# Weight preparation: later ramp loads for the second and third head groups, and part of the head centring moved from the Scalar to the Vector engine

A Trainium2 kernel in raw Bass, reviewed for correctness before it was run.

## The reference

~~~python
import numpy as np
import jax
import jax.numpy as jnp
def _softmax(x, axis=-1):
    return jax.nn.softmax(x, axis=axis)
def _gelu(x):
    return jax.nn.gelu(x, approximate=True)
def _silu(x):
    return jax.nn.silu(x)
def _sigmoid(x):
    return jax.nn.sigmoid(x)
def _layernorm(x, axis=-1, eps=1e-05):
    m = jnp.mean(x, axis=axis, keepdims=True)
    v = jnp.var(x, axis=axis, keepdims=True)
    return (x - m) / jnp.sqrt(v + eps)
def _scatter_add(tgt, idx, src, axis=0):
    return tgt.at[idx].add(src)
def _segment_sum(src, seg, n):
    return jax.ops.segment_sum(src, seg, n)
kernel_name = 'mk_flamingo_gated_d1_seqx_r4_f1fa02'
def setup_inputs(seed: int=0):
    np.random.seed(seed)
    _w = jnp.asarray
    def _rec_inputs():
        import jax
        import jax.numpy as jnp
        _rk = jax.random.key(seed)
        x = -4.161e-06 + 1 * jax.random.normal(jax.random.fold_in(_rk, 1), (4, 512, 512), jnp.float32)
        _lenS = 512 - jax.random.randint(jax.random.fold_in(_rk, 7), (4,), 0, max(1, 512 // 4) + 1, jnp.int32)
        _lenS2 = 512 - jax.random.randint(jax.random.fold_in(_rk, 8), (4,), 0, max(1, 512 // 4) + 1, jnp.int32)
        _ctx_2048P = jax.random.normal(jax.random.fold_in(_rk, 11), (4, 16, 512), jnp.float32)
        _ctx_2048c = jax.random.dirichlet(jax.random.fold_in(_rk, 511), 0.3 * jnp.ones((16,), jnp.float32), (4, 512))
        _ctx_2048t = jnp.einsum('bsk,bkd->bsd', _ctx_2048c, _ctx_2048P)
        _ctx_2048t = _ctx_2048t * jax.lax.rsqrt(jnp.mean(jnp.square(_ctx_2048t)) + 1e-12) * 0.953939
        ctx_2048 = -0.000192764 + 0.999654 * (_ctx_2048t + 0.3 * jax.random.normal(jax.random.fold_in(_rk, 611), (4, 512, 512), jnp.float32))
        _g = jax.random.normal(jax.random.fold_in(_rk, 9001), (2, 1), jnp.float32)
        _g = jnp.sign(_g) * jnp.maximum(jnp.abs(_g), 1.0) + (_g == 0) * 1.0
        g_xattn = _g[0]
        g_ffn = _g[1]
        return (x, ctx_2048, g_xattn, g_ffn)
    x, ctx_2048, g_xattn, g_ffn = _rec_inputs()
    def _L0_xattn_setup():
        import jax, jax.numpy as jnp
        import numpy as np
        FP8_MAX = 448.0
        EPS = 1e-05
        def _fp8_roundtrip(x):
            return x.astype(jnp.float8_e4m3fn).astype(jnp.float32)
        def _div_clamp_fp8(x, scale):
            y = jnp.clip(x.astype(jnp.float32) / scale, -FP8_MAX, FP8_MAX)
            y = y.astype(jnp.bfloat16).astype(jnp.float32)
            return _fp8_roundtrip(y)
        def _ln(x, w, b):
            mu = jnp.mean(x, axis=-1, keepdims=True)
            var = jnp.mean(jnp.square(x - mu), axis=-1, keepdims=True)
            return (x - mu) * jax.lax.rsqrt(var + EPS) * w + b
        def _fp8_linear_pertensor(x, wq, w_scale, in_scale):
            xq = _div_clamp_fp8(x, in_scale)
            return jnp.einsum('bsi,oi->bso', xq * in_scale, wq) * w_scale
        def _gqa(q, k, v):
            scale = 1.0 / np.sqrt(q.shape[-1])
            scores = jnp.einsum('bsghd,btgd->bghst', q, k) * scale
            p = jax.nn.softmax(scores, axis=-1)
            return jnp.einsum('bghst,btgd->bsghd', p, v)
        key = jax.random.key(seed)
        ks = jax.random.split(key, 8)
        B, S, SC, H, NH, G, D = (2, 512, 128, 512, 16, 8, 128)
        def qw(k, out_f, in_f):
            w = jax.random.normal(k, (out_f, in_f), jnp.float32) * 0.02
            sc = jnp.max(jnp.abs(w)) / FP8_MAX
            return (_fp8_roundtrip(w / sc), sc.astype(jnp.float32))
        wq, wq_s = qw(ks[0], NH * D, H)
        wqx, wqx_s = qw(ks[1], NH * D, H)
        wk, wk_s = qw(ks[2], G * D, H)
        wv, wv_s = qw(ks[3], G * D, H)
        wproj, wp_s = qw(ks[4], H, 2 * NH * D)
        return {'hidden_states': jax.random.normal(ks[5], (B, S, H), jnp.float32), 'cond': jax.random.normal(ks[6], (B, SC, H), jnp.float32), 'ln_w': jnp.ones((H,), jnp.float32), 'ln_b': jnp.zeros((H,), jnp.float32), 'wq': wq, 'wq_scale': wq_s, 'q_in_scale': jnp.full((H,), 0.05, jnp.float32), 'wqx': wqx, 'wqx_scale': wqx_s, 'qx_in_scale': jnp.full((H,), 0.05, jnp.float32), 'wk': wk, 'wk_scale': wk_s, 'k_in_scale': jnp.full((H,), 0.05, jnp.float32), 'wv': wv, 'wv_scale': wv_s, 'v_in_scale': jnp.full((H,), 0.05, jnp.float32), 'w_kv_x': jax.random.normal(ks[7], (2 * G * D, H), jnp.float32) * 0.02, 'qln_w': jnp.ones((D,), jnp.float32), 'qln_b': jnp.zeros((D,), jnp.float32), 'kln_w': jnp.ones((D,), jnp.float32), 'kln_b': jnp.zeros((D,), jnp.float32), 'qxln_w': jnp.ones((D,), jnp.float32), 'qxln_b': jnp.zeros((D,), jnp.float32), 'kxln_w': jnp.ones((D,), jnp.float32), 'kxln_b': jnp.zeros((D,), jnp.float32), 'wproj': wproj, 'proj_w_scale': wp_s, 'proj_in_scale': jnp.asarray(0.05, jnp.float32), 'proj_smooth': jnp.full((2 * NH * D,), 0.05, jnp.float32)}
    _L0_xattn_all = _L0_xattn_setup()
    _L0_xattn_in = {k: v for k, v in _L0_xattn_all.items() if k in ('ln_w', 'ln_b', 'wq', 'wq_scale', 'q_in_scale', 'wqx', 'wqx_scale', 'qx_in_scale', 'wk', 'wk_scale', 'k_in_scale', 'wv', 'wv_scale', 'v_in_scale', 'w_kv_x', 'qln_w', 'qln_b', 'kln_w', 'kln_b', 'qxln_w', 'qxln_b', 'kxln_w', 'kxln_b', 'wproj', 'proj_w_scale', 'proj_in_scale', 'proj_smooth')}
    del _L0_xattn_all
    def _L0_ffn_setup():
        import jax, jax.numpy as jnp
        import numpy as np
        EPS = 1e-05
        def _quant_weight(w):
            scale = jnp.clip(jnp.mean(jnp.abs(w)), EPS, None)
            wq = jnp.clip(jnp.round(w / scale), -1.0, 1.0) * scale
            return w + jax.lax.stop_gradient(wq - w)
        def _quant_act(x):
            scale = 127.0 / jnp.clip(jnp.max(jnp.abs(x), axis=-1, keepdims=True), EPS, None)
            xq = jnp.clip(jnp.round(x * scale), -128.0, 127.0) / scale
            return x + jax.lax.stop_gradient(xq - x)
        def bitlinear(x, w):
            return jnp.einsum('btc,oc->bto', _quant_act(x), _quant_weight(w))
        key = jax.random.key(seed)
        k1, k2, k3 = jax.random.split(key, 3)
        B, T, C, F = (2, 1024, 512, 2048)
        x = jax.random.normal(k1, (B, T, C), dtype=jnp.float32)
        w_gate_up = jax.random.normal(k2, (2 * F, C), dtype=jnp.float32) * 0.02
        w_down = jax.random.normal(k3, (C, F), dtype=jnp.float32) * 0.02
        return {'x': x, 'w_gate_up': w_gate_up, 'w_down': w_down}
    _L0_ffn_all = _L0_ffn_setup()
    _L0_ffn_in = {k: v for k, v in _L0_ffn_all.items() if k in ('w_gate_up', 'w_down')}
    del _L0_ffn_all
    return {'x': x, 'ctx_2048': ctx_2048, 'g_xattn': g_xattn, 'g_ffn': g_ffn, 'L0_xattn_ln_w': _L0_xattn_in['ln_w'], 'L0_xattn_ln_b': _L0_xattn_in['ln_b'], 'L0_xattn_wq': _L0_xattn_in['wq'], 'L0_xattn_wq_scale': _L0_xattn_in['wq_scale'], 'L0_xattn_q_in_scale': _L0_xattn_in['q_in_scale'], 'L0_xattn_wqx': _L0_xattn_in['wqx'], 'L0_xattn_wqx_scale': _L0_xattn_in['wqx_scale'], 'L0_xattn_qx_in_scale': _L0_xattn_in['qx_in_scale'], 'L0_xattn_wk': _L0_xattn_in['wk'], 'L0_xattn_wk_scale': _L0_xattn_in['wk_scale'], 'L0_xattn_k_in_scale': _L0_xattn_in['k_in_scale'], 'L0_xattn_wv': _L0_xattn_in['wv'], 'L0_xattn_wv_scale': _L0_xattn_in['wv_scale'], 'L0_xattn_v_in_scale': _L0_xattn_in['v_in_scale'], 'L0_xattn_w_kv_x': _L0_xattn_in['w_kv_x'], 'L0_xattn_qln_w': _L0_xattn_in['qln_w'], 'L0_xattn_qln_b': _L0_xattn_in['qln_b'], 'L0_xattn_kln_w': _L0_xattn_in['kln_w'], 'L0_xattn_kln_b': _L0_xattn_in['kln_b'], 'L0_xattn_qxln_w': _L0_xattn_in['qxln_w'], 'L0_xattn_qxln_b': _L0_xattn_in['qxln_b'], 'L0_xattn_kxln_w': _L0_xattn_in['kxln_w'], 'L0_xattn_kxln_b': _L0_xattn_in['kxln_b'], 'L0_xattn_wproj': _L0_xattn_in['wproj'], 'L0_xattn_proj_w_scale': _L0_xattn_in['proj_w_scale'], 'L0_xattn_proj_in_scale': _L0_xattn_in['proj_in_scale'], 'L0_xattn_proj_smooth': _L0_xattn_in['proj_smooth'], 'L0_ffn_w_gate_up': _L0_ffn_in['w_gate_up'], 'L0_ffn_w_down': _L0_ffn_in['w_down']}
def reference(x, ctx_2048, g_xattn, g_ffn, L0_xattn_ln_w, L0_xattn_ln_b, L0_xattn_wq, L0_xattn_wq_scale, L0_xattn_q_in_scale, L0_xattn_wqx, L0_xattn_wqx_scale, L0_xattn_qx_in_scale, L0_xattn_wk, L0_xattn_wk_scale, L0_xattn_k_in_scale, L0_xattn_wv, L0_xattn_wv_scale, L0_xattn_v_in_scale, L0_xattn_w_kv_x, L0_xattn_qln_w, L0_xattn_qln_b, L0_xattn_kln_w, L0_xattn_kln_b, L0_xattn_qxln_w, L0_xattn_qxln_b, L0_xattn_kxln_w, L0_xattn_kxln_b, L0_xattn_wproj, L0_xattn_proj_w_scale, L0_xattn_proj_in_scale, L0_xattn_proj_smooth, L0_ffn_w_gate_up, L0_ffn_w_down):
    import jax
    import jax.numpy as jnp
    def _L0_xattn_ref(hidden_states, cond, ln_w, ln_b, wq, wq_scale, q_in_scale, wqx, wqx_scale, qx_in_scale, wk, wk_scale, k_in_scale, wv, wv_scale, v_in_scale, w_kv_x, qln_w, qln_b, kln_w, kln_b, qxln_w, qxln_b, kxln_w, kxln_b, wproj, proj_w_scale, proj_in_scale, proj_smooth):
        import jax, jax.numpy as jnp
        import numpy as np
        FP8_MAX = 448.0
        EPS = 1e-05
        def _fp8_roundtrip(x):
            return x.astype(jnp.float8_e4m3fn).astype(jnp.float32)
        def _div_clamp_fp8(x, scale):
            y = jnp.clip(x.astype(jnp.float32) / scale, -FP8_MAX, FP8_MAX)
            y = y.astype(jnp.bfloat16).astype(jnp.float32)
            return _fp8_roundtrip(y)
        def _ln(x, w, b):
            mu = jnp.mean(x, axis=-1, keepdims=True)
            var = jnp.mean(jnp.square(x - mu), axis=-1, keepdims=True)
            return (x - mu) * jax.lax.rsqrt(var + EPS) * w + b
        def _fp8_linear_pertensor(x, wq, w_scale, in_scale):
            xq = _div_clamp_fp8(x, in_scale)
            return jnp.einsum('bsi,oi->bso', xq * in_scale, wq) * w_scale
        def _gqa(q, k, v):
            scale = 1.0 / np.sqrt(q.shape[-1])
            scores = jnp.einsum('bsghd,btgd->bghst', q, k) * scale
            p = jax.nn.softmax(scores, axis=-1)
            return jnp.einsum('bghst,btgd->bsghd', p, v)
        b, s, _ = hidden_states.shape
        sc = cond.shape[1]
        d = qln_w.shape[0]
        nh = wq.shape[0] // d
        g = wk.shape[0] // d
        hpg = nh // g
        ln_out = _ln(hidden_states, ln_w, ln_b)
        q = _fp8_linear_pertensor(ln_out, wq, wq_scale, q_in_scale).reshape(b, s, g, hpg, d)
        q = _ln(q, qln_w, qln_b)
        k = _fp8_linear_pertensor(ln_out, wk, wk_scale, k_in_scale).reshape(b, s, g, d)
        k = _ln(k, kln_w, kln_b)
        v = _fp8_linear_pertensor(ln_out, wv, wv_scale, v_in_scale).reshape(b, s, g, d)
        core = _gqa(q, k, v).reshape(b, s, nh * d)
        qx = _fp8_linear_pertensor(ln_out, wqx, wqx_scale, qx_in_scale).reshape(b, s, g, hpg, d)
        qx = _ln(qx, qxln_w, qxln_b)
        kvx = jnp.einsum('bsi,oi->bso', cond, w_kv_x)
        kx, vx = jnp.split(kvx, 2, axis=-1)
        kx = _ln(kx.reshape(b, sc, g, d), kxln_w, kxln_b)
        vx = vx.reshape(b, sc, g, d)
        xout = _gqa(qx, kx, vx).reshape(b, s, nh * d)
        cat = jnp.concatenate([core, xout], axis=-1)
        catq = _div_clamp_fp8(cat, proj_smooth)
        return jnp.einsum('bsi,oi->bso', catq, wproj) * (proj_in_scale * proj_w_scale)
    def _L0_ffn_ref(x, w_gate_up, w_down):
        import jax, jax.numpy as jnp
        import numpy as np
        EPS = 1e-05
        def _quant_weight(w):
            scale = jnp.clip(jnp.mean(jnp.abs(w)), EPS, None)
            wq = jnp.clip(jnp.round(w / scale), -1.0, 1.0) * scale
            return w + jax.lax.stop_gradient(wq - w)
        def _quant_act(x):
            scale = 127.0 / jnp.clip(jnp.max(jnp.abs(x), axis=-1, keepdims=True), EPS, None)
            xq = jnp.clip(jnp.round(x * scale), -128.0, 127.0) / scale
            return x + jax.lax.stop_gradient(xq - x)
        def bitlinear(x, w):
            return jnp.einsum('btc,oc->bto', _quant_act(x), _quant_weight(w))
        h = bitlinear(x, w_gate_up)
        a, b = jnp.split(h, 2, axis=-1)
        h = jax.nn.silu(a) * b
        return bitlinear(h, w_down)
    x = x + jnp.tanh(g_xattn[0]) * _L0_xattn_ref(_layernorm(x, axis=-1), ctx_2048, L0_xattn_ln_w, L0_xattn_ln_b, L0_xattn_wq, L0_xattn_wq_scale, L0_xattn_q_in_scale, L0_xattn_wqx, L0_xattn_wqx_scale, L0_xattn_qx_in_scale, L0_xattn_wk, L0_xattn_wk_scale, L0_xattn_k_in_scale, L0_xattn_wv, L0_xattn_wv_scale, L0_xattn_v_in_scale, L0_xattn_w_kv_x, L0_xattn_qln_w, L0_xattn_qln_b, L0_xattn_kln_w, L0_xattn_kln_b, L0_xattn_qxln_w, L0_xattn_qxln_b, L0_xattn_kxln_w, L0_xattn_kxln_b, L0_xattn_wproj, L0_xattn_proj_w_scale, L0_xattn_proj_in_scale, L0_xattn_proj_smooth)
    x = x + jnp.tanh(g_ffn[0]) * _L0_ffn_ref(_layernorm(x, axis=-1), L0_ffn_w_gate_up, L0_ffn_w_down)
    return x
_drawn_inputs = setup_inputs
def setup_inputs(seed=0):
    import zlib
    import numpy as np
    out = dict(_drawn_inputs(seed))
    spreads = {'L0_xattn_ln_w': (1.0, 0.6),
     'L0_xattn_ln_b': (0.0, 0.1),
     'L0_xattn_q_in_scale': (0.05000000074505806, 0.6),
     'L0_xattn_qx_in_scale': (0.05000000074505806, 0.6),
     'L0_xattn_k_in_scale': (0.05000000074505806, 0.6),
     'L0_xattn_v_in_scale': (0.05000000074505806, 0.6),
     'L0_xattn_qln_w': (1.0, 0.6),
     'L0_xattn_qln_b': (0.0, 0.8),
     'L0_xattn_kln_w': (1.0, 0.6),
     'L0_xattn_kln_b': (0.0, 0.8),
     'L0_xattn_qxln_w': (1.0, 0.6),
     'L0_xattn_qxln_b': (0.0, 0.8),
     'L0_xattn_kxln_w': (1.0, 0.6),
     'L0_xattn_kxln_b': (0.0, 0.8),
     'L0_xattn_proj_smooth': (0.05000000074505806, 0.2)}
    factors = {}
    for name, (base, spread) in spreads.items():
        noise = np.random.default_rng([zlib.crc32(name.encode()), seed]).standard_normal(out[name].shape)
        drawn = base * np.exp(spread * noise) if base else spread * noise
        out[name] = jnp.asarray(drawn.astype(out[name].dtype))
    for name, factor in factors.items():
        out[name] = (out[name] * factor).astype(out[name].dtype)
    return out
~~~

## The kernel before

This version passed the check below.

Parts that the change does not touch are left out, as marked.

~~~python
from contextlib import ExitStack
import concourse.bass as bass
from concourse import mybir
ALU = mybir.AluOpType
ACT = mybir.ActivationFunctionType
AX = mybir.AxisListType.X
F32 = mybir.dt.float32
F16 = mybir.dt.float16
BF16 = mybir.dt.bfloat16
U16 = mybir.dt.uint16
RMAX = bass.bass_isa.ReduceOp.max
EPS = 1e-5
MAGIC = 12582912.0
NB, S, DM, D, NG = 4, 512, 512, 128, 8
NT = NB * 4
NIT = NB * NG
SLOTS = 16
NSLOT = NIT * SLOTS
NHC = NIT * 4
VSCALE = 2.0 ** -14
PSCALE = 2.0 ** 11
HEAD_VEC = [0, 0, 1, 1, 2, 3]
HEAD_ORDER = [0, 4, 1, 5, 2, 3]
RATIO_OF = [0, 0, 1, 1, 2, 3]
FIRST, PAST = -26, NSLOT + 20
PVLAG = 9
PVS = ((0,), (1, 2), (3,), ())
GEMM_AT = 9
TILES = ((0, 0), (0, 1), (1, 0), (1, 1), (2, 0), (2, 1), (3, 0), (3, 1))
HEADS_AT = (10, 12, 14, 16, 18, 22)
FACTORS_AT = 6
TILE_LOAD = (-8, -4, -3, -1, -13, -12)
RAMP_LOAD = (-27, -26, -25, -20, -20, -19)
W0_AT = -22
PREP = {"mean": 2, "near": 3, "far": 4, "hi": 5, "lo": 6}
KV_AT = {"spread": 3, "whole": 4, "fac": 5}
KV_PREP = {"part": 2, "mid": 6, "hi": 7, "lo": 8}
STORE_W = 10
POOL_HI = 2
ACT_NORM = 2 * 4
WG_AT, CAT_AT, X2_AT = (448, 490), (474, 498), 507
RAMP = -4
OUT_AT = {"clip": 17, "field": 18, "step": 19, "add": 20, "sub": (21, 23), "store": 26}
JOBS_FROM = 92
SCALE_AT = {"sum": 218, "whole": 228, "fac": 229}
FLAG_AT = {"sum": 366, "whole": 372, "fac": 373}
X_AT = {
    "load": (1, 2, 3, 4),
    "stats": (6, 8, 9, 10),
    "rstd": (10,),
    "norm": (13, 14, 15, 16),
    "turn": (19, 24, 35, 51),
    "ctx": (62, 63, 64, 65),
    "quant": tuple(28 + k * 19 // 10 for k in range(40)),
    "bound": (70, 72, 74, 76),
    "cxp": (82,),
    "cxs": (83,),
    "cxw": (84,),
    "cxf": (85,),
    "mid": (90, 92, 94, 96),
    "parts": (104, 104, 104, 104),
}
EARLY = (0, 8, 16, 24, 31)
SPLIT = (23, 29)
COLS = [(0, 256, 0), (256, 512, 1), (512, 640, 2), (640, 768, 3)]
def tiles_at(n, step=0):
    it, j = divmod(n - GEMM_AT + 2 * SLOTS, SLOTS)
    return [(it, *TILES[j // 2])] if j % 2 == step and 0 <= it < NIT else []
def heads_at(n):
    out = []
    for o in range(6):
        it, j = divmod(n - HEADS_AT[o] + SLOTS, SLOTS)
        if j == 0 and 0 <= it < NIT:
            out.append((it, o))
    return out
def place_of(it, t):
    return it * 6 + (t if it < 2 else (t + 2) % 6)
def load_slot(it, t):
    return RAMP_LOAD[t] if it == 1 else (it - 2) * SLOTS + TILE_LOAD[t]
def tiles_of(n, after):
    return [(it, t) for it in range(1, NG) for t in (4, 5, 0, 1, 2, 3) if load_slot(it, t) == n - after]
def prep_at(n, what):
    return [(it, t) for it, t in tiles_of(n, PREP[what]) if t < 4]
def kv_prep_at(n, what):
    return [(it, t) for it, t in tiles_of(n, KV_PREP[what]) if t >= 4]
def kv_at(n, what):
    return [it for it in range(1, NG) if n == load_slot(it, 4) + KV_AT[what]]
def x_steps(n, what):
    b, at = divmod(n, NG * SLOTS)
    if not 0 <= b < NB - 1:
        return []
    return [(b + 1, t) for t, when in enumerate(X_AT[what]) if when == at]
def out_at(n):
    hc, t = divmod(n - PVLAG, 4)
    return [hc] if 0 <= hc < NHC and t == 2 else []
def pairs_at(n, when):
    pair, j = divmod(n - when, 8)
    return [pair] if j == 0 and 0 <= pair < NHC // 2 else []
def stored(pairs, i):
    return 16 * ((pairs - i + 2) // 3)
SUMS = [("sum", "wgu", j, j) for j in range(32)] + [("sum", "wd", j, 32 + j) for j in range(16)]
SPLITS = [("split", "wp", j, j) for j in range(32)]
TERNS = [("tern", "wgu", j, j) for j in range(32)] + [("tern", "wd", j, 32 + j) for j in range(16)]
JOBS = SUMS + SPLITS[:8] + [("scale", None, 0, 0)] + TERNS[:20]
JOBS += [t for i in range(4) for t in SPLITS[8 + 6 * i:14 + 6 * i] + TERNS[20 + i:21 + i]] + TERNS[24:]
JOB_SPANS = ((92, 231, 56), (232, 233, 1), (236, 288, 20), (288, 362, 28), (362, 442, 24))
K0 = 6 * NG
LAST_SPLIT = max(m for m, job in enumerate(JOBS) if job[0] == "split")
LAST_SUM = max(m for m, job in enumerate(JOBS) if job[0] == "sum")
# ... lines 110 to 116 left out
JOB_AT = job_slots()
# ... lines 118 to 143 left out
JV, JB = job_tables()
# ... lines 145 to 147 left out
def ring_tables():
# ... lines 149 to 159 left out
    for n, use in order:
# ... lines 161 to 167 left out
            older[use] = last[k]
        last[k] = use
    return bank, older, [last[k] for k in range(4)]
BANK, OLDER, RAMP_LAST = ring_tables()
def xy_value(b, kt, v):
    return v * 4 + kt + 1 if b == 0 else 16 * b + 4 * kt + v + 1
def xq_value(b, v):
    return v + 1 if b == 0 else 4 + 8 * (b - 1) + 4 + v + 1
class Queue:
    def __init__(self, engine, name, sems):
        self.e, self.name, self.sems = engine, name, sems
        self.passed, self.links = {}, 0
    def wait_ge(self, sem, value):
        if value > self.passed.get(sem, 0):
            self.passed[sem] = value
            self.e.wait_ge(self.sems[sem], value)
    def done(self, instruction):
        self.links += 1
        instruction.then_inc(self.sems[self.name], 1)
        self.e.wait_ge(self.sems[self.name], self.links)
SEMS = (
    "const x_ld ctx_ld w_ld0 w_ld1 raw_ld0 raw_ld1 raw_ld2 w_st0 w_st1 cat_st0 cat_st1 cat_st2 l_st0 l_st1 "
    "wg_ld wd_ld wpl_ld cat_ld0 cat_ld1 x2_ld0 x2_ld1 o_st0 o_st1 "
    "pre_v pre_p pre_a pre_h pre_r pre_f pre_w const_ready x_mv x_rs x_n x_tr xy x_w x_q "
    "cx_pt cxp cxs cxw cxf cx_md cx_hi cx_lo wxp wxs wxw wxf wx_pt wm wc w_hi w_dn gf "
    "ga gb vh vx_lo a_st b_st a_rs b_rs a_n b_n b_na hd_tr y32 hd_hi hd_lo "
    "scores mx exp rc sc hi lo tr0 tr1 tr2 tr3 pv o_y o_c o_w o_q "
    "l_sum l_r l_ar l_sc l_t1 l_t2 l_hi l_lo l_ab l_fr l_fa flag "
    "id_b pj x1 f_mv f_rs h1b h1_tr h1t gu sl hh hx h2m hq m3 h2_tr hqt dn fin "
    "pe_own dve_own act_own pool_own sp_own"
).split()
def flamingo(nc, x, ctx, w4, wkv, lnp, insc, hln, smooth, scal, wp, wgu, wd, ident, out):
    ws = nc.dram_tensor("ws", (NG, 128, 8192), F16, kind="Internal").ap()
    catd = nc.dram_tensor("catd", (NB, 128, 32, S), F16, kind="Internal").ap()
    wpld = nc.dram_tensor("wpld", (128, 32, 512), F16, kind="Internal").ap()
    wgt = nc.dram_tensor("wgt", (128, 32, 512), BF16, kind="Internal").ap()
    wdt = nc.dram_tensor("wdt", (128, 16, 512), BF16, kind="Internal").ap()
    with ExitStack() as top:
        psum = top.enter_context(nc.psum_tensor("psum", [128, 8, 512], F32))
        def sbt(stack, name, shape, dt):
            return stack.enter_context(nc.sbuf_tensor(name, shape, dt))
        c = lambda name, shape, dt=F32: sbt(top, name, shape, dt)
        idf = c("idf", [128, 128])
        ones, spread = c("ones", [128, 128]), c("spread", [128, 128])
        lnp_s, hln_s = c("lnp_s", [128, 8]), c("hln_s", [128, 4, 2])
        smo_s, scal_s = c("smo_s", [128, 32]), c("scal_s", [128, 8])
        ratio = c("ratio", [128, 4, 6])
        ysc, ybi = c("ysc", [128, 4, 4]), c("ybi", [128, 4, 4])
        eps6, mhalf = [c(f"eps6_{i}", [128, 6]) for i in range(4)], c("mhalf", [128, 8])
# ... lines 217 to 220 left out
        wsc = c("wsc", [128, 8])
        wmean, magic = c("wmean", [128, 3, 5]), c("magic", [128, 1])
        wbt = c("wbt", [128, 2, 8192], F16)
        xqt = c("xqt", [128, 2, 4, 2048], BF16)
# ... lines 225 to 278 left out
        SB = lambda n: psum[:, n % 4, :]
        OB = psum[:, 4, :]
        PJ = lambda T: psum[:, 2 if T == 1 else 0, :]
        TR = psum[:, 1, :].bitcast(BF16)
        DN = psum[:, 2, :]
        AB = [(psum[:, 3, :], psum[:, 4, :]), (psum[:, 5, :], psum[:, 6, :])]
        TR2 = psum[:, 7, :].bitcast(BF16)
        WBANK = lambda it: psum[:, BANK["W", it] if it else 4, 0:128]
        CBANK = lambda b: psum[:, BANK["C", b] if b else 4, 128:256]
        XBANK = lambda b, kt: psum[:, BANK["X", 4 * b + kt], :] if b > 0 else psum[:, kt, :]
# ... lines 289 to 294 left out
        s = {name: top.enter_context(nc.semaphore("s_" + name)) for name in SEMS}
# ... lines 296 to 304 left out
        def weights_over(q):
            q.wait_ge("gb", NIT * 4)
            q.wait_ge("cx_lo", NB * 4)
            q.wait_ge("l_ab", JV["l_ab", LAST_SPLIT])
            for m in (len(JOBS) - 2, len(JOBS) - 1):
                q.wait_ge(f"l_st{(K0 + m) % 2}", JV[f"l_st{(K0 + m) % 2}", m])
        def sp_program(handle):
            q = Queue(handle, "sp_own", s)
            e = q.e
            def load_x(b, t):
                q.wait_ge("cx_lo", 4 * b)
                e.dma_start(xt[:, t, :], x[b * S + t * 128:b * S + (t + 1) * 128, :]).then_inc(s["x_ld"], 16)
            def load_ctx(b, kt):
                q.wait_ge("x_tr", 4 * b + 4)
                e.dma_start(xt[:, kt, :], ctx[b][:, kt, :]).then_inc(s["ctx_ld"], 16)
            def load_raw(it, t):
                k = place_of(it, t)
                q.wait_ge("w_dn", k - 2)
                src = wkv[it][:, (t - 4) * 512:(t - 3) * 512] if t >= 4 else w4[it][:, t * 768:(t + 1) * 768]
                e.dma_start(raw[k % 3][:, 0:src.shape[1]], src).then_inc(s[f"raw_ld{k % 3}"], 16)
            def store_w(it, k):
                cols = slice(k * 1024, (k + 1) * 1024)
                q.wait_ge("w_dn", it * 6 + 6)
                e.dma_start(ws[it][:, cols], wbt[:, it % 2, cols]).then_inc(s[f"w_st{it % 2}"], 16)
            def load_w(it, k):
# ... lines 330 to 333 left out
            def turn(n):
                q.wait_ge("hi", n + 1)
                q.wait_ge("lo", n + 1)
                q.wait_ge("pv", n // 4 - 1)
                e.dma_start_transpose(pt_part(n), pp[n % 4][:].rearrange("p u t -> p (u t)")).then_inc(s[f"tr{n % 4}"], 16)
            def load_job(m):
# ... lines 340 to 343 left out
                if m < 2:
                    q.wait_ge("w_dn", K0)
                elif JOBS[m - 2][0] == "sum":
                    q.wait_ge("l_sum", JV["l_sum", m - 2])
                elif JOBS[m - 2][0] == "tern":
                    q.wait_ge("l_t2", JV["l_t2", m - 2])
                elif JOBS[m - 2][0] == "split":
                    q.wait_ge("l_ab", JV["l_ab", m - 2])
                e.dma_start(raw[k % 2][:, 0:512], late_src[src][:, j, :]).then_inc(s[f"raw_ld{k % 2}"], 16)
            def store_job(m):
                what, src, j, _ = JOBS[m]
                i = (K0 + m) % 2
                if what == "tern":
                    q.wait_ge("l_t2", JV["l_t2", m])
                    dst = wgt if src == "wgu" else wdt
                    e.dma_start(dst[:, j, :], raw[i][:, 512:768].bitcast(BF16)).then_inc(s[f"l_st{i}"], 16)
                elif what == "split":
                    q.wait_ge("l_lo", JV["l_lo", m])
                    e.dma_start(wpld[:, j], raw[i][:, 512:768].bitcast(F16)).then_inc(s[f"l_st{i}"], 16)
            def load_cat(u):
                b, h = divmod(u, 2)
# ... lines 365 to 448 left out
        def pe_program(handle):
            q = Queue(handle, "pe_own", s)
            e = q.e
            def read(kind, i):
# ... lines 453 to 463 left out
                elif kind == "W":
                    q.wait_ge("wxf", i + 1)
                elif kind == "C":
                    q.wait_ge("cxf", i + 1)
                else:
                    q.wait_ge("l_sc" if kind == "S" else "flag", 1)
# ... lines 470 to 472 left out
            def w_whole(it):
                if it:
                    free_bank(("W", it))
                else:
                    q.wait_ge("cxf", 1)
                q.wait_ge("wxs", it + 1)
                e.matmul(WBANK(it), ones[:], spread[:], start=True, stop=True).then_inc(s["wxw"], 1)
            def c_whole(b):
                if b:
                    free_bank(("C", b))
                q.wait_ge("cxs", b + 1)
                e.matmul(CBANK(b), ones[:], spread[:], start=True, stop=True).then_inc(s["cxw"], 1)
            def scale_whole():
                free_bank(("S", 0))
# ... lines 487 to 502 left out
            def gemm(it, tt, part):
                b, i, n = it // NG, it % 2, it * 4 + tt
                xv = xq[b % 2][:].bitcast(F16)
                if part == 0:
                    free_bank(("A", n))
                    if tt == 0:
                        if b == 0:
                            q.wait_ge("w_dn", it * 6 + (6 if it > 1 else 4))
                        else:
                            q.wait_ge(f"w_ld{i}", 128 * ((it - NG) // 2 + 1))
# ... lines 513 to 516 left out
                if part == 3 and tt == 0:
                    q.wait_ge("cx_lo", 4 * b + 4)
                    if b == 0:
                        q.wait_ge("w_dn", it * 6 + 6)
                bank = psum[:, BANK["A" if part < 2 else "B", n], :]
                ts = slice(tt * 128, (tt + 1) * 128)
# ... lines 523 to 548 left out
            def scores(n):
# ... lines 550 to 552 left out
                q.wait_ge("hd_lo", it * 6 + max(HEAD_ORDER.index(jq), HEAD_ORDER.index(jk)) + 1)
                q.wait_ge("lo", n - 3)
                if n < 4:
                    read(*RAMP_LAST[n])
# ... lines 557 to 629 left out
            for n in range(FIRST, PAST):
# ... lines 631 to 652 left out
                if 0 <= k < len(EARLY) - 1:
                    q.wait_ge("lo", NSLOT)
                    project(0, EARLY[k], EARLY[k + 1])
            for T in range(NT + 2):
# ... lines 657 to 687 left out
        def dve_program(handle):
# ... lines 689 to 696 left out
            def ctx_part(b, kt):
                q.wait_ge("ctx_ld", 64 * (b + 1))
                q.wait_ge("cxp", b)
                e.tensor_reduce(cpt[:, kt:kt + 1], xt[:, kt, :], AX, ALU.max,
                                apply_absolute_value=True).then_inc(s["cx_pt"], 1)
            def ctx_max(b):
                q.wait_ge("cx_pt", 4 * b + 4)
                e.tensor_reduce(cmx[:, b, 0:1], cpt[:], AX, ALU.max, apply_absolute_value=True).then_inc(s["cxp"], 1)
            def ctx_factor(b):
                factor(CBANK(b), cmx[:, b, 1:2], cfa[:, b:b + 1], "cx", b)
            def ctx_lo(b, kt):
                q.wait_ge("cx_hi", 4 * b + kt + 1)
                e.tensor_tensor(ctxh[:, 1, kt, :], xt[:, kt, :], ctxh[:, 0, kt, :], ALU.subtract).then_inc(s["cx_lo"], 1)
            def head_sums(it, t):
                k = place_of(it, t)
                r, h = raw[k % 3], 2 if t >= 4 else 5
                src = r[:, 0:512].rearrange("p (k n) -> p k n", k=2)[:, :, 0:128] if t >= 4 else \
                    r[:, 0:640].rearrange("p (k n) -> p k n", k=5)
                q.wait_ge(f"raw_ld{k % 3}", JV[f"raw_ld{k % 3}", k])
                q.wait_ge("wc", k - 2)
                return e.tensor_reduce(wmean[:, k % 3, 0:h], src, AX, ALU.add)
            def head_means(it, t):
                k = place_of(it, t)
                q.done(head_sums(it, t))
                e.scalar_tensor_tensor(wmean[:, k % 3, :], wmean[:, k % 3, :], -1.0 / D, ratio[:, t, 0:5],
                                       ALU.mult, ALU.mult).then_inc(s["wm"], 1)
            def kv_part(it, t):
                head_sums(it, t).then_inc(s["wx_pt"], 1)
                last = e.tensor_reduce(wmx[:, it, t - 2:t - 1], raw[place_of(it, t) % 3][:, 0:512], AX, ALU.max,
                                       apply_absolute_value=True)
                if t == 5:
                    q.done(last)
                    e.tensor_tensor(wmx[:, it, 0:1], wmx[:, it, 2:3], wmx[:, it, 3:4], ALU.max).then_inc(s["wxp"], 1)
            def kv_factor(it):
                k = place_of(it, 4) % 3
                factor(WBANK(it), wmx[:, it, 1:2], wfa[:, it:it + 1], "wx", it)
                q.wait_ge("wxf", it + 1)
                q.wait_ge("wx_pt", 2 * it + 2)
                e.tensor_scalar(wmean[:, k:k + 2, 0:2], wmean[:, k:k + 2, 0:2], -1.0 / D, wfa[:, it:it + 1],
                                ALU.mult, ALU.mult).then_inc(s["wm"], 2)
            def x_stats(b, t):
                if t == 0:
                    q.wait_ge("x_ld", 64 * (b + 1))
                q.wait_ge("x_rs", b)
                q.done(e.bn_stats(xst[:, t, :], xt[:, t, :]))
                e.bn_aggr(xmv[:, t, :], xst[:, t, :]).then_inc(s["x_mv"], 1)
            def x_norm(b, t):
                q.wait_ge("x_rs", b + 1)
                e.tensor_scalar(xt[:, t, :], xt[:, t, :], xmv[:, t, 0:1], xr[:, t, 3:4],
                                ALU.subtract, ALU.mult).then_inc(s["x_n"], 1)
            def to_e4m3(src, tmp, dst):
                q.done(e.tensor_scalar(src, src, 448.0, -448.0, ALU.min, ALU.max))
                q.done(e.tensor_scalar(tmp.bitcast(U16), src.bitcast(U16), 0x7F80, None, ALU.bitwise_and))
                q.done(e.tensor_scalar(tmp, tmp, 24.0, 0.375, ALU.mult, ALU.max))
                q.done(e.tensor_tensor(src, src, tmp, ALU.add))
                return e.tensor_tensor(dst, src, tmp, ALU.subtract)
            def x_quant(b, k):
                part, step = divmod(k, 5)
# ... lines 755 to 767 left out
                elif step == 3:
                    e.tensor_tensor(src, src, tmp, ALU.add).then_inc(done, 1)
                else:
                    e.tensor_tensor(src.bitcast(F16), src, tmp, ALU.subtract).then_inc(s["x_q"], 1)
# ... lines 772 to 815 left out
            def recip(n):
                k = slice(n % 8, n % 8 + 1)
                q.wait_ge("exp", n + 1)
                e.reciprocal(psm[:, k], psm[:, k]).then_inc(s["rc"], 1)
            def lo(n):
                k = n % 4
                q.wait_ge("hi", n + 1)
                e.scalar_tensor_tensor(pp[k][:, 1, :], SB(n), prs[:, n % 8:n % 8 + 1], pp[k][:, 0, :],
                                       ALU.mult, ALU.subtract).then_inc(s["lo"], 1)
            def out_step(pair, step):
                y, tmp = cy[pair % 3][:], cc[:]
# ... lines 827 to 849 left out
            def weight_sums():
                q.wait_ge("l_sum", JV["l_sum", LAST_SUM])
                q.done(e.tensor_reduce(wsc[:, 0:1], wsum[:, 0:32], AX, ALU.add))
                e.tensor_reduce(wsc[:, 1:2], wsum[:, 32:48], AX, ALU.add).then_inc(s["l_r"], 1)
            def weight_scales():
                q.wait_ge("l_ar", 1)
# ... lines 856 to 858 left out
            def low_sum():
                q.wait_ge("l_ab", JV["l_ab", LAST_SPLIT])
                e.tensor_reduce(lsum[:, 32:33], lsum[:, 0:32], AX, ALU.add).then_inc(s["l_fr"], 1)
            def low_flag():
                q.wait_ge("l_fa", 1)
                e.tensor_scalar(flag[:], psum[:, BANK["F", 0], 0:1], 0.0, None, ALU.not_equal).then_inc(s["flag"], 1)
            def residual(T):
# ... lines 866 to 868 left out
                q.wait_ge("fin", T - 2)
                e.scalar_tensor_tensor(xx[:], PJ(T), cproj[:], xr2[T % 2], ALU.mult, ALU.add).then_inc(s["x1"], 1)
                q.wait_ge("x1", T + 1)
                q.done(e.bn_stats(fst[:], xx[:]))
# ... lines 873 to 896 left out
            def quant_h(T):
# ... lines 898 to 904 left out
                for half_ in range(2):
                    part = slice(half_ * 1024, (half_ + 1) * 1024)
                    e.tensor_scalar(hh[:, part], hh[:, part], m[:, 1:2], MAGIC, ALU.mult, ALU.add).then_inc(s["h2m"], 1)
                for half_ in range(2):
                    part = slice(half_ * 1024, (half_ + 1) * 1024)
# ... lines 910 to 913 left out
            def finish(T):
# ... lines 915 to 917 left out
                e.scalar_tensor_tensor(fo[T % 2][:], DN, am2[T % 3][:, 3:4], x1[T % 3][:],
                                       ALU.mult, ALU.add).then_inc(s["fin"], 1)
            q.wait_ge("const", 96)
            e.memset(mhalf[:], -0.5)
# ... lines 922 to 983 left out
                        norm_b(it, tt)
                        v_lo(it, tt)
                    else:
                        v_lo(it, tt)
            def stats(n):
                for it, tt, half in tiles_at(n):
                    if half == 0:
                        stats_a(it, tt)
                    else:
                        stats_b(it, tt)
            for n in range(FIRST, PAST):
                if 0 <= n - 1 < NSLOT:
                    recip(n - 1)
                if 0 <= n < NSLOT:
                    row_max(n)
                if 0 <= n - 2 < NSLOT:
                    lo(n - 2)
                for tiles, at in ((stats, n - 1), (norms, n - 2)) if n < RAMP else ((norms, n - 2), (stats, n - 1)):
                    tiles(at)
                for k, step in enumerate(("field", "step", "add")):
                    for pair in pairs_at(n, OUT_AT[step]):
                        out_step(pair, k)
                for it, kt in prep_at(n, "mean"):
                    head_means(it, kt)
                for it, t in kv_prep_at(n, "part"):
                    kv_part(it, t)
                for it in kv_at(n, "fac"):
                    kv_factor(it)
                for b, t in x_steps(n, "stats"):
                    x_stats(b, t)
                for b, t in x_steps(n, "norm"):
                    x_norm(b, t)
                for b, k in x_steps(n, "quant"):
                    x_quant(b, k)
                for b, kt in x_steps(n, "bound"):
                    ctx_part(b, kt)
                for b, _ in x_steps(n, "cxp"):
                    ctx_max(b)
                for b, _ in x_steps(n, "cxf"):
                    ctx_factor(b)
                for b, kt in x_steps(n - 1, "parts"):
                    if kt >= 2:
                        ctx_lo(b, kt)
                if n == SCALE_AT["sum"]:
                    weight_sums()
                if n == SCALE_AT["fac"]:
                    weight_scales()
                if n == FLAG_AT["sum"]:
                    low_sum()
# ... lines 1033 to 1054 left out
        def act_program(handle):
            q = Queue(handle, "act_own", s)
            e = q.e
            def x_turned(b, kt, v):
# ... lines 1059 to 1062 left out
                e.activation(xq[b % 2][:, v, kt * 512:(kt + 1) * 512], XBANK(b, kt), ACT.Identity,
                             bias=ybi[:, v, kt:kt + 1], scale=ysc[:, v, kt:kt + 1]).then_inc(s["xy"], 1)
            def w_mid(it, kt, first, last):
                k = place_of(it, kt)
                q.wait_ge("wm", k + 1)
                for h in range(first, last):
                    cols = raw[k % 3][:, h * 128:(h + 1) * 128]
# ... lines 1070 to 1073 left out
                if last == 6:
                    ins.then_inc(s["wc"], 1)
            def w_hi(it, kt):
                k, i = place_of(it, kt), it % 2
                q.wait_ge("wc", k + 1)
                q.wait_ge("gb", (it - 1) * 4)
                q.wait_ge(f"w_st{i}", 128 * (it // 2))
                e.activation(wb[i][:, 0, kt, :], raw[k % 3][:], ACT.Copy).then_inc(s["w_hi"], 1)
            def kv_mid(it, t):
                k = place_of(it, t)
                q.wait_ge("wm", k + 1)
                r = raw[k % 3][:, 0:512].rearrange("p (k n) -> p k n", k=2)
                for kt in range(2):
                    e.activation(r[:, kt, 0:128], r[:, kt, 0:128], ACT.Identity, bias=wmean[:, k % 3, kt:kt + 1],
                                 scale=wfa[:, it:it + 1])
                e.activation(r[:, :, 128:256], r[:, :, 128:256], ACT.Copy, scale=wfa[:, it:it + 1]).then_inc(s["wc"], 1)
            def kv_hi(it, t):
                k, i = place_of(it, t), it % 2
                q.wait_ge("wc", k + 1)
                q.wait_ge("gb", (it - 1) * 4)
                q.wait_ge(f"w_st{i}", 128 * (it // 2))
                e.activation(wkvb[i][:, 0, 2 * t - 8:2 * t - 6], raw[k % 3][:, 0:512].rearrange("p (k n) -> p k n", k=2),
                             ACT.Copy).then_inc(s["w_hi"], 1)
            def ctx_mid(b, kt):
                q.wait_ge("cxf", b + 1)
                e.activation(xt[:, kt, :], xt[:, kt, :], ACT.Copy, scale=cfa[:, b:b + 1]).then_inc(s["cx_md"], 1)
            def ctx_hi(b, kt):
                q.wait_ge("cx_md", 4 * b + kt + 1)
                q.wait_ge("gb", b * NG * 4)
                e.activation(ctxh[:, 0, kt, :], xt[:, kt, :], ACT.Copy).then_inc(s["cx_hi"], 1)
            def v_hi(it, tt):
                n, ix = it * 4 + tt, it % 3
# ... lines 1106 to 1131 left out
            def scale(n):
                k = slice(n % 8, n % 8 + 1)
                q.wait_ge("rc", n + 1)
                q.wait_ge("lo", n - 7)
                e.activation(prs[:, k], psm[:, k], ACT.Copy, scale=PSCALE).then_inc(s["sc"], 1)
            def hi(n):
                q.wait_ge("sc", n + 1)
                q.wait_ge(f"tr{n % 4}", 16 * (n // 4))
                e.activation(pp[n % 4][:, 0, :], SB(n), ACT.Copy, scale=prs[:, n % 8:n % 8 + 1]).then_inc(s["hi"], 1)
            def o_out(hc):
                it, k, _, ft = out_place(hc)
                q.wait_ge("pv", hc + 1)
                q.wait_ge(f"cat_st{hc // 2 % 3}", 16 * (hc // 6))
                f = kfac[it % 4][:, k:k + 1] if k >= 2 else aco[:, ft:ft + 1]
                q.wait_ge("gf", it + 1)
                e.activation(cy[hc // 2 % 3][:, hc % 2 * 512:(hc % 2 + 1) * 512], OB, ACT.Copy,
                             scale=f).then_inc(s["o_y"], 1)
            def job_hi(m):
                j, i = JOBS[m][2], (K0 + m) % 2
                q.wait_ge(f"raw_ld{i}", JV[f"raw_ld{i}", K0 + m])
                e.activation(wps[:, j, :], raw[i][:, 0:512], ACT.Copy).then_inc(s["l_hi"], 1)
            def job(m):
                what, src, j, col = JOBS[m]
# ... lines 1155 to 1192 left out
            for n in range(FIRST, PAST):
                if 0 <= n - 1 < NSLOT:
                    scale(n - 1)
                if 0 <= n < NSLOT:
                    exps(n)
                if 0 <= n - 1 < NSLOT:
                    hi(n - 1)
                for hc in out_at(n):
                    o_out(hc)
                for it, tt, half in tiles_at(n - 1):
                    if half == 1:
                        v_hi(it, tt)
                for it, tt, half in tiles_at(n - 2):
                    if half == 1 and it * 4 + tt >= ACT_NORM:
                        norm_b(it, tt)
                for it, o in heads_at(n):
                    head_y(it, o)
                for b, kt in x_steps(n, "turn"):
                    x_turned(b, kt, 0)
                    x_turned(b, kt, 1)
                for b, kt in x_steps(n - 1, "turn"):
                    x_turned(b, kt, 2)
                    x_turned(b, kt, 3)
                for it, kt in prep_at(n, "near"):
                    w_mid(it, kt, 0, 3)
                for it, kt in prep_at(n, "far"):
                    w_mid(it, kt, 3, 6)
                for it, kt in prep_at(n, "hi"):
                    if it < POOL_HI:
                        w_hi(it, kt)
                for it, t in kv_prep_at(n, "mid"):
                    kv_mid(it, t)
                for it, t in kv_prep_at(n, "hi"):
                    if it < POOL_HI:
                        kv_hi(it, t)
                for b, kt in x_steps(n, "mid"):
                    ctx_mid(b, kt)
                for b, kt in x_steps(n, "parts"):
                    ctx_hi(b, kt)
                if JOB_AT.get(n, -1) >= 0 and JOBS[JOB_AT[n]][0] == "split":
                    job_hi(JOB_AT[n])
                for at in (n, n - 2):
                    m = JOB_AT.get(at, -1)
                    if m >= 0 and (JOBS[m][0] == "tern") == (at == n):
                        job(m)
            weights_over(q)
            def copy_h1(T):
                q.wait_ge("h1_tr", T + 1)
                q.wait_ge("gu", (T - 2) * 4 + 4)
# ... lines 1242 to 1268 left out
        def pool_program(handle):
            q = Queue(handle, "pool_own", s)
            e = q.e
            def w_spread(it):
                q.wait_ge("wxp", it + 1)
                q.wait_ge("wxw", it)
                q.wait_ge("cxw", 1)
                e.tensor_scalar(spread[:], idf[:], wmx[:, it, 0:1], 1.0, ALU.mult, ALU.mult).then_inc(s["wxs"], 1)
            def c_spread(b):
                q.wait_ge("cxp", b + 1)
                q.wait_ge("cxw", b)
                if b:
                    q.wait_ge("wxw", NG)
                e.tensor_scalar(spread[:], idf[:], cmx[:, b, 0:1], 1.0, ALU.mult, ALU.mult).then_inc(s["cxs"], 1)
            def group_factors(it):
                b, g = divmod(it, NG)
                f = kfac[it % 4]
                q.wait_ge("cxf", b + 1)
                q.wait_ge("wxf", g + 1)
                q.wait_ge("o_y", (it - 3) * 4)
                e.tensor_scalar(f[:, 0:1], cmx[:, b, 1:2], wmx[:, g, 1:2], 2.0 ** -20, ALU.mult, ALU.mult)
                q.done(e.tensor_scalar(f[:, 1:2], cfa[:, b:b + 1], wfa[:, g:g + 1], 1.0, ALU.mult, ALU.mult))
                e.tensor_scalar(eps6[it % 4][:, 5:6], f[:, 1:2], f[:, 1:2], EPS * D, ALU.mult, ALU.mult)
                e.tensor_scalar(f[:, 2:4], aco[:, 16 + 2 * g:18 + 2 * g], f[:, 0:1], 8.0,
                                ALU.mult, ALU.mult).then_inc(s["gf"], 1)
            def ctx_lo(b, kt):
                q.wait_ge("cx_hi", 4 * b + kt + 1)
                e.tensor_tensor(ctxh[:, 1, kt, :], xt[:, kt, :], ctxh[:, 0, kt, :], ALU.subtract).then_inc(s["cx_lo"], 1)
            def w_hi(it, kt):
                k, i = place_of(it, kt), it % 2
                q.wait_ge("wc", k + 1)
                q.wait_ge("gb", (it - 1) * 4)
                q.wait_ge(f"w_st{i}", 128 * (it // 2))
                e.tensor_scalar(wb[i][:, 0, kt, :], raw[k % 3][:], 1.0, 1.0, ALU.mult, ALU.mult).then_inc(s["w_hi"], 1)
            def kv_hi(it, t):
                k, i = place_of(it, t), it % 2
                q.wait_ge("wc", k + 1)
                q.wait_ge("gb", (it - 1) * 4)
                q.wait_ge(f"w_st{i}", 128 * (it // 2))
                e.tensor_scalar(wkvb[i][:, 0, 2 * t - 8:2 * t - 6], raw[k % 3][:, 0:512].rearrange("p (k n) -> p k n", k=2),
                                1.0, 1.0, ALU.mult, ALU.mult).then_inc(s["w_hi"], 1)
            def w_lo(it, kt):
                k, i = place_of(it, kt), it % 2
                q.wait_ge("w_hi", k + 1)
                e.tensor_tensor(wb[i][:, 1, kt, :], raw[k % 3][:], wb[i][:, 0, kt, :], ALU.subtract).then_inc(s["w_dn"], 1)
            def kv_lo(it, t):
                k, i, h = place_of(it, t), it % 2, slice(2 * t - 8, 2 * t - 6)
                q.wait_ge("w_hi", k + 1)
                e.tensor_tensor(wkvb[i][:, 1, h], raw[k % 3][:, 0:512].rearrange("p (k n) -> p k n", k=2),
                                wkvb[i][:, 0, h], ALU.subtract).then_inc(s["w_dn"], 1)
            def x_rstd(b):
                v, m = xmv[:, :, 1], mhalf[:, 0:4]
                r = [xr[:, :, k] for k in range(4)]
                q.wait_ge("x_mv", 4 * b + 4)
                q.wait_ge("pre_h", 1)
                q.wait_ge("x_n", 4 * b)
                q.done(e.tensor_scalar(r[0], v, 1.0, EPS, ALU.mult, ALU.add))
                q.done(e.tensor_tensor(r[1], r[0], m, ALU.pow))
                q.done(e.tensor_tensor(r[0], r[1], r[1], ALU.mult))
                q.done(e.tensor_tensor(r[2], r[0], v, ALU.mult))
                q.done(e.tensor_scalar(r[2], r[2], 1.0, EPS, ALU.mult, ALU.add))
                q.done(e.tensor_tensor(r[0], r[2], m, ALU.pow))
                e.tensor_tensor(r[3], r[0], r[1], ALU.mult).then_inc(s["x_rs"], 1)
            def rstd_a(it, tt):
# ... lines 1333 to 1335 left out
                q.wait_ge("a_n", n - 1)
                q.wait_ge("gf", it + 1)
                q.done(e.tensor_tensor(rs[:, 0, :].rearrange("p (a h) -> p a h", h=2),
                                       ast[n % 2][:].rearrange("p a (h k) -> p a h k", k=3)[:, :, :, 2],
                                       eps6[it % 4][:, 0:4].rearrange("p (a h) -> p a h", h=2), ALU.add))
                e.tensor_tensor(rs[:, 1, :], rs[:, 0, :], mhalf[:, 0:4], ALU.pow).then_inc(s["a_rs"], 1)
            def rstd_b(it, tt):
# ... lines 1343 to 1345 left out
                wait_b_n(q, n - 1)
                q.wait_ge("gf", it + 1)
                q.done(e.tensor_tensor(rs[:, 0, :], bst[n % 2][:].rearrange("p (h k) -> p h k", k=3)[:, :, 2],
                                       eps6[it % 4][:, 4:6], ALU.add))
                e.tensor_tensor(rs[:, 1, :], rs[:, 0, :], mhalf[:, 0:2], ALU.pow).then_inc(s["b_rs"], 1)
            def head_hi(it, o):
                j, n = HEAD_ORDER[o], it * 6 + o
                q.wait_ge("y32", n + 1)
                q.wait_ge("scores", (it - 1) * SLOTS)
                e.tensor_scalar(qk[it % 2][:, j, 0, :], y32[n % 2][:], 1.0, 1.0, ALU.mult,
                                ALU.mult).then_inc(s["hd_hi"], 1)
# ... lines 1357 to 1448 left out
def layout(i):
    import numpy as np
    get = lambda k: np.asarray(i[k])
    L = lambda k: get("L0_xattn_" + k)
# ... lines 1453 to 1479 left out
def kernel(**inputs):
# ... lines 1481 to 1484 left out
    args = [nc.dram_tensor(k, v.shape, mybir.dt.from_np(v.dtype), kind="ExternalInput").ap()
            for k, v in arrays.items()]
    out = nc.dram_tensor("out_0", (NB * S, DM), F32, kind="ExternalOutput").ap()
# ... lines 1488 to 1491 left out
~~~

## The change

The change spreads the weight preparation of head groups 1 and 2 over the ramp so that it crowds the first slots less. Group 1's later tiles load at -16, -14 and -13, and group 2 gets its own table, `NEXT_LOAD`. From group 2 on, the Vector engine centres the first two 128-column heads of each query tile in one `scalar_tensor_tensor`, and ACT does the other four. A new semaphore `w_ce` tells Pool when the Vector engine's share is ready for the split into high and low halves.

~~~diff
--- before.py
+++ after.py
@@ -29,16 +29,18 @@
 TILES = ((0, 0), (0, 1), (1, 0), (1, 1), (2, 0), (2, 1), (3, 0), (3, 1))
 HEADS_AT = (10, 12, 14, 16, 18, 22)
 FACTORS_AT = 6
 TILE_LOAD = (-8, -4, -3, -1, -13, -12)
-RAMP_LOAD = (-27, -26, -25, -20, -20, -19)
+RAMP_LOAD = (-27, -26, -25, -16, -14, -13)
+NEXT_LOAD = (-5, 0, 1, 2, -8, -7)
 W0_AT = -22
-PREP = {"mean": 2, "near": 3, "far": 4, "hi": 5, "lo": 6}
+PREP = {"mean": 2, "centre": 3, "near": 3, "far": 4, "hi": 5, "lo": 6}
 KV_AT = {"spread": 3, "whole": 4, "fac": 5}
 KV_PREP = {"part": 2, "mid": 6, "hi": 7, "lo": 8}
 STORE_W = 10
 POOL_HI = 2
 ACT_NORM = 2 * 4
+DVE_MID = 2
 WG_AT, CAT_AT, X2_AT = (448, 490), (474, 498), 507
 RAMP = -4
 OUT_AT = {"clip": 17, "field": 18, "step": 19, "add": 20, "sub": (21, 23), "store": 26}
 JOBS_FROM = 92
@@ -75,9 +77,9 @@
     return out
 def place_of(it, t):
     return it * 6 + (t if it < 2 else (t + 2) % 6)
 def load_slot(it, t):
-    return RAMP_LOAD[t] if it == 1 else (it - 2) * SLOTS + TILE_LOAD[t]
+    return (RAMP_LOAD, NEXT_LOAD)[it - 1][t] if it <= 2 else (it - 2) * SLOTS + TILE_LOAD[t]
 def tiles_of(n, after):
     return [(it, t) for it in range(1, NG) for t in (4, 5, 0, 1, 2, 3) if load_slot(it, t) == n - after]
 def prep_at(n, what):
     return [(it, t) for it, t in tiles_of(n, PREP[what]) if t < 4]
@@ -188,9 +190,9 @@
 SEMS = (
     "const x_ld ctx_ld w_ld0 w_ld1 raw_ld0 raw_ld1 raw_ld2 w_st0 w_st1 cat_st0 cat_st1 cat_st2 l_st0 l_st1 "
     "wg_ld wd_ld wpl_ld cat_ld0 cat_ld1 x2_ld0 x2_ld1 o_st0 o_st1 "
     "pre_v pre_p pre_a pre_h pre_r pre_f pre_w const_ready x_mv x_rs x_n x_tr xy x_w x_q "
-    "cx_pt cxp cxs cxw cxf cx_md cx_hi cx_lo wxp wxs wxw wxf wx_pt wm wc w_hi w_dn gf "
+    "cx_pt cxp cxs cxw cxf cx_md cx_hi cx_lo wxp wxs wxw wxf wx_pt wm w_ce wc w_hi w_dn gf "
     "ga gb vh vx_lo a_st b_st a_rs b_rs a_n b_n b_na hd_tr y32 hd_hi hd_lo "
     "scores mx exp rc sc hi lo tr0 tr1 tr2 tr3 pv o_y o_c o_w o_q "
     "l_sum l_r l_ar l_sc l_t1 l_t2 l_hi l_lo l_ab l_fr l_fa flag "
     "id_b pj x1 f_mv f_rs h1b h1_tr h1t gu sl hh hx h2m hq m3 h2_tr hqt dn fin "
@@ -719,8 +721,14 @@
                 k = place_of(it, t)
                 q.done(head_sums(it, t))
                 e.scalar_tensor_tensor(wmean[:, k % 3, :], wmean[:, k % 3, :], -1.0 / D, ratio[:, t, 0:5],
                                        ALU.mult, ALU.mult).then_inc(s["wm"], 1)
+            def head_centre(it, t):
+                k = place_of(it, t)
+                q.wait_ge("wm", k + 1)
+                r = raw[k % 3][:, 0:256].rearrange("p (k n) -> p k n", k=2)
+                e.scalar_tensor_tensor(r, r, ratio[:, t, 0:1], wmean[:, k % 3, 0:2].unsqueeze(2).broadcast_to([128, 2, 128]),
+                                       ALU.mult, ALU.add).then_inc(s["w_ce"], 1)
             def kv_part(it, t):
                 head_sums(it, t).then_inc(s["wx_pt"], 1)
                 last = e.tensor_reduce(wmx[:, it, t - 2:t - 1], raw[place_of(it, t) % 3][:, 0:512], AX, ALU.max,
                                        apply_absolute_value=True)
@@ -1004,8 +1012,11 @@
                     for pair in pairs_at(n, OUT_AT[step]):
                         out_step(pair, k)
                 for it, kt in prep_at(n, "mean"):
                     head_means(it, kt)
+                for it, kt in prep_at(n, "centre"):
+                    if it >= DVE_MID:
+                        head_centre(it, kt)
                 for it, t in kv_prep_at(n, "part"):
                     kv_part(it, t)
                 for it in kv_at(n, "fac"):
                     kv_factor(it)
@@ -1213,9 +1224,9 @@
                 for b, kt in x_steps(n - 1, "turn"):
                     x_turned(b, kt, 2)
                     x_turned(b, kt, 3)
                 for it, kt in prep_at(n, "near"):
-                    w_mid(it, kt, 0, 3)
+                    w_mid(it, kt, 2 if it >= DVE_MID else 0, 3)
                 for it, kt in prep_at(n, "far"):
                     w_mid(it, kt, 3, 6)
                 for it, kt in prep_at(n, "hi"):
                     if it < POOL_HI:
@@ -1295,8 +1306,9 @@
                 q.wait_ge("cx_hi", 4 * b + kt + 1)
                 e.tensor_tensor(ctxh[:, 1, kt, :], xt[:, kt, :], ctxh[:, 0, kt, :], ALU.subtract).then_inc(s["cx_lo"], 1)
             def w_hi(it, kt):
                 k, i = place_of(it, kt), it % 2
+                q.wait_ge("w_ce", (it - DVE_MID) * 4 + kt + 1)
                 q.wait_ge("wc", k + 1)
                 q.wait_ge("gb", (it - 1) * 4)
                 q.wait_ge(f"w_st{i}", 128 * (it // 2))
                 e.tensor_scalar(wb[i][:, 0, kt, :], raw[k % 3][:], 1.0, 1.0, ALU.mult, ALU.mult).then_inc(s["w_hi"], 1)
~~~

## The check

The check is the build for the chip, then a run in the instruction-level simulator with its race detector on. The run must end, and the outputs must be finite and agree with the reference within bounds. The ways it can end:

A. it passes
B. a data race: two accesses to the same memory (SBUF, PSUM or DRAM) that nothing orders, a PSUM bank conflict among them
C. a semaphore race: a wait that different increments can meet, or an increment or clear that is not ordered with a wait and can change what the wait sees
D. deadlock or hang: instructions wait on each other for ever, whether the build finds the cycle, the simulator stops, or the run times out
E. NaN or inf turns up in an output or on the way
F. wrong values: finite, but they differ from the reference by more than the check allows
G. a read of memory that was never written or still holds another tile's data, or an access out of bounds
H. the build refuses the kernel: no space, an operand or instruction that the hardware rules do not allow, or a check of the builder such as low-precision accumulation
I. the chip stops the program with an error

## The review, before the run

**New semaphore.** `head_centre` adds one to `w_ce` per query tile, for `it >= 2`, in the order t = 0..3. Pool waits for `(it - DVE_MID) * 4 + kt + 1`, so tile (2,0) waits for 1 and (7,3) for 24, which matches. ACT's own `w_hi` runs only for `it < 2`.

**Centring.** DVE writes `raw[k % 3][:, 0:256]` and ACT starts at h = 2 (column 256), so they are disjoint. `RATIO_OF` begins 0, 0, so one ratio column for both heads is plausible. The `wmean` read is released safely through `w_ce`, `w_hi`, `w_dn`, `raw_ld` and the next `head_sums`. Shapes are [128, 2, 128] with a broadcast input.

**Group 1 order.** Places 6..11 load at -27, -26, -25, -16, -14, -13. The kv steps come after tile 3's at every stage. `gemm` for group 1 starts at slot -7 and waits for `w_dn` 10; `w_lo(1,3)` is at -10. Safe.

**Group 2 order.** `wm`, `wc`, `w_hi` and `w_dn` all identify a tile by count, so increments must come in `place_of` order: (2,4)=12, (2,5)=13, (2,0)=14, (2,1)=15, (2,2)=16. The kv path is two slots longer than the query path (`lo` 8 against 6, `hi` 7 against 5, `mid` 6 against `far` 4). The old table had t = 5 at -12 and t = 0 at -8, a gap of 4. The new one has -7 and -5, a gap of 2, so every stage ties:
- `wm`: `head_means(2,0)` and `kv_factor(2)` both fall in slot -3, and DVE runs the mean first. ACT is saved because `w_mid(2,0,2,3)` waits for 15 before `kv_mid(2,4)`.
- `wc`: `w_mid(2,0,3,6)` and `kv_mid(2,5)` both fall in slot -1. ACT's loop runs "far" before kv "mid", so 14 is reached by place 14, not 13.
- `w_hi`: `w_hi(2,0)` and `kv_hi(2,5)` both fall in slot 0.
- `w_dn`: `w_lo(2,0)` and `kv_lo(2,5)` both fall in slot 1.

Pool's loop is not shown; ACT and DVE both put query tiles before kv tiles. With that order `w_hi(2,0)` waits for `wc` 15 and covers `kv_hi(2,5)`, and `w_lo(2,0)` waits for `w_hi` 15. The `w_dn` counts then become 13 for `kv_lo(2,4)`, 14 for `w_lo(2,0)` and 15 for `kv_lo(2,5)`.

`load_raw(2,2)` has k = 16, writes `raw[1]` and waits `q.wait_ge("w_dn", k - 2)`, that is 14. Place 13 also lives in `raw[1]`, and `kv_lo(2,5)` still has to read its columns 0:512. The wait is met by a tile in `raw[2]`, so nothing orders the DMA write with that Pool read.

With kv first on Pool, `kv_hi(2,5)` waits for `wc` 14, which `w_mid(2,0)` supplies before `kv_mid(2,5)` has written `raw[1]`. Only a mixed order, or some incidental wait, escapes both.

**Deadlock.** `kv_factor(1)` moves from slot -15 to -9. `group_factors(1)` on Pool waits for `wxf` 2. `FACTORS_AT = 6`, read like `GEMM_AT`, puts it at slot -10. If it stands ahead of `rstd_a(0,3)` in that slot, DVE's `norm_a(0,3)` at -9 blocks before `kv_factor(1)`, which closes a cycle. The order is hidden.

SP's `load_raw(3,4)` at slot 3 now waits for `w_dn` 16, produced by `w_lo(2,1)` at Pool slot 6, and later transposes queue behind it. This is a stall, and a cycle only if the transposes sit late in SP's slot.

**Other.** Reduce numerics are unchanged. The PSUM ring appears to be generated from the slots. Store waits for `w_dn` 12 depend on loads at or before -13.

Least trust: `NEXT_LOAD`'s gap between t = 5 and t = 0, against the `w_dn` wait in `load_raw`.

A 0.18, B 0.53, C 0.03, D 0.20, E 0.01, F 0.02, G 0.01, H 0.02, I 0.00
Forecast: B.

## The result

The version failed with a data race.

~~~text
RaceCondition: Single-core race (core 0)
WRITE(raw1) without proper synchronization with prior op READ(raw1) which is Pool instruction #82, but this WRITE is only synchronized with Pool instructions through #81. The current op is SDMA packets on HWDGE queue of SP (qSPDynamicHW) engines 0,1,2,3,4,5,6,7,8,9,10,11,12,13,14,15 (#45 on engine 0).
Prior Instruction I-30727 :  PL TensorTensor out=[dt.float16@wbt_set+7680:[[16384, 128], [1, 512]]] in=[dt.float32@raw1_set:[[768, 128], [1, 512]], dt.float16@wbt_set+6656:[[16384, 128], [1, 512]]] op=AluOpType.subtract  update:S[s_w_dn]++1
Current Instruction I-112 :  SP DMACopy wait:S[s_w_dn]>=14 out=[dt.float32@raw1_set:[[768, 128], [1, 768]]] in=[dt.float32@in_w4_set+787968:[[3072, 128], [1, 768]]] queue=qSPDynamicHW mode=Copy oob_is_err=True cce_op=AluOpType.bypass single_packet=False ant_dge_precooked=True  update:S[s_raw_ld1]+=16
~~~

## The repair

A later version passed the same check. Against the failing version:

~~~diff
--- before.py
+++ after.py
@@ -25,19 +25,19 @@
 FIRST, PAST = -26, NSLOT + 20
 PVLAG = 9
 PVS = ((0,), (1, 2), (3,), ())
 GEMM_AT = 9
 TILES = ((0, 0), (0, 1), (1, 0), (1, 1), (2, 0), (2, 1), (3, 0), (3, 1))
 HEADS_AT = (10, 12, 14, 16, 18, 22)
 FACTORS_AT = 6
 TILE_LOAD = (-8, -4, -3, -1, -13, -12)
 RAMP_LOAD = (-27, -26, -25, -16, -14, -13)
-NEXT_LOAD = (-5, 0, 1, 2, -8, -7)
+FIRST_LOADS = {1: RAMP_LOAD, 2: (-4, 0, 1, 2, -8, -7), 3: (9, 12, 13, 15, 5, 6)}
 W0_AT = -22
 PREP = {"mean": 2, "centre": 3, "near": 3, "far": 4, "hi": 5, "lo": 6}
 KV_AT = {"spread": 3, "whole": 4, "fac": 5}
 KV_PREP = {"part": 2, "mid": 6, "hi": 7, "lo": 8}
 STORE_W = 10
 POOL_HI = 2
 ACT_NORM = 2 * 4
 DVE_MID = 2
 WG_AT, CAT_AT, X2_AT = (448, 490), (474, 498), 507
@@ -72,19 +72,19 @@
     out = []
     for o in range(6):
         it, j = divmod(n - HEADS_AT[o] + SLOTS, SLOTS)
         if j == 0 and 0 <= it < NIT:
             out.append((it, o))
     return out
 def place_of(it, t):
     return it * 6 + (t if it < 2 else (t + 2) % 6)
 def load_slot(it, t):
-    return (RAMP_LOAD, NEXT_LOAD)[it - 1][t] if it <= 2 else (it - 2) * SLOTS + TILE_LOAD[t]
+    return FIRST_LOADS[it][t] if it in FIRST_LOADS else (it - 2) * SLOTS + TILE_LOAD[t]
 def tiles_of(n, after):
     return [(it, t) for it in range(1, NG) for t in (4, 5, 0, 1, 2, 3) if load_slot(it, t) == n - after]
 def prep_at(n, what):
     return [(it, t) for it, t in tiles_of(n, PREP[what]) if t < 4]
 def kv_prep_at(n, what):
     return [(it, t) for it, t in tiles_of(n, KV_PREP[what]) if t >= 4]
 def kv_at(n, what):
     return [it for it in range(1, NG) if n == load_slot(it, 4) + KV_AT[what]]
 def x_steps(n, what):
~~~

## Why

**What the message names.** The write is SP instruction I-112, `wait:S[s_w_dn]>=14`. It reads `in_w4_set+787968`. One group of `w4` is 128 × 3072 = 393216 elements, so 787968 = 2 × 393216 + 2 × 768, which is group 2, tile 2. `place_of(2, 2)` is 16, `raw[16 % 3]` is `raw[1]`, and `q.wait_ge("w_dn", k - 2)` gives 14. This is `load_raw(2, 2)`.

The read is a Pool subtract over 512 columns of `raw1`, so it is a `kv_lo`; its output at 7680 of `wbt` is the low half for t = 5 in the first of the two weight sets. For group 2 that tile has place 13, and 13 % 3 is 1.

**The assumption.** Place 16 takes over the buffer of place 13. The wait for 14 proves place 13 finished only if place 13's increment is among the first fourteen. Incrementing `w_dn` in order of place gives this, since the fourteenth increment then comes from place 13. `w_dn` only counts and does not say which tile finished.

**What broke the order.** The low half of a kv tile is made 8 slots after its load, that of a query tile 6 slots after. `NEXT_LOAD = (-5, 0, 1, 2, -8, -7)` therefore puts these at:
- `kv_lo(2, 4)`: -8 + 8 = 0
- `kv_lo(2, 5)`: -7 + 8 = 1
- `w_lo(2, 0)`: -5 + 6 = 1

The last two share slot 1, so the order of the statements in Pool's loop decides. Groups 0 and 1 give 12 and `kv_lo(2, 4)` gives 13. The message orders the write after Pool #81 but not #82, the `kv_lo`. No other tile of group 2 reaches its low half before slot 6, so the fourteenth increment is that of `w_lo(2, 0)`, place 14, in `raw[2]`. It lets SP overwrite `raw[1]` while `kv_lo(2, 5)` may still be reading it. Before the change, t = 5 loaded at -12 and t = 0 at -8, so the low halves fell at -4 and -2, in order.

**The repair.** For the reported race only the first entry of group 2's table matters: -5 becomes -4. `w_lo(2, 0)` moves to slot 2, after `kv_lo(2, 5)` in slot 1. The fourteenth increment is then place 13's, and the unchanged wait covers the read. The mean, `wc` and `w_hi` steps of tile (2, 0) also fall one slot later, which removes the same ties on `wm`, `wc` and `w_hi`. This is a cure by schedule: the data are really ordered. The wait itself still relies on the t = 5 load standing at least three slots before the t = 0 load.

Apart from that entry and group 3's row, the dictionary `FIRST_LOADS` and the new lookup restate the table. Group 3's row moves its loads from 8, 12, 13, 15, 3, 4 to 9, 12, 13, 15, 5, 6. In the failing version its low halves were already in order (12 against 14), so this row does not touch the reported race. It issues the kv loads nearer to the slots where their `w_dn` waits can be met, and leaves a gap of three slots between the t = 5 and t = 0 loads, where there were four. `head_centre`, `w_ce` and `DVE_MID` stay untouched and have no part in the fault.

**Not settled.** The -4 alone was not run. Pool's loop is left out, so the position of `w_lo` before `kv_lo` rests on the message and the count. Whether the other ties would have raised reports is not shown.

## On a chip

It could do harm: the load may overwrite columns of `raw[1]` before Pool has subtracted them, giving a silently wrong low half of the kv weights of group 2, because the Trainium architecture page calls unsynchronised access to the same memory a real hazard. By the figures on the skill's GPSIMD and DMA pages, the 512-column two-input subtract takes roughly 1.1 µs (512 × 2.6 cycles at 1.2 GHz) against about 0.6 µs to the first byte of a DMA from SP, so an overlap is plausible; no run on a chip is shown.

## The review in hindsight

The review named the fault and the right letter. The deciding step was to write out slots for each counter rather than check totals: "The new one has -7 and -5, a gap of 2, so every stage ties". It then took a wait that turns a count into permission to overwrite: "`load_raw(2,2)` has k = 16, writes `raw[1]` and waits `q.wait_ge("w_dn", k - 2)`, that is 14", and saw that this is met by "a tile in `raw[2]`". The tool reported exactly this pair.

Pool's loop is left out, and the review handled that properly: it inferred query tiles before kv tiles from the ACT and DVE loops, and also argued the opposite order.

The 0.20 on deadlock rested on `RAMP_LOAD` delaying `kv_factor(1)` and on group 3's early loads. The repaired version keeps `RAMP_LOAD` as it was and passes, so the first worry was unfounded, though the lines that would close it are left out. The repair does move three of group 3's loads later, in line with the stall the review predicted there.

## What to carry to other kernels

Where one semaphore counts completions from several paths and a buffer is reused on a value such as `k - 2`, the wait proves a given tile finished only while that tile's increment is among those counted, which increments in tile order provide. When load times change, recompute the slot of every increment on every path and look for ties or swaps, because paths of different depth (here 6 and 8 slots) need a minimum gap between loads. In a tie, the order of statements in the engine's loop decides which tile the count stands for. Slots order increments made by one engine's program; increments from several engines or from DMAs need a check of their own.
